# A change to a kernel

A Trainium2 kernel in raw Bass. Each change is traced through the code before it is run; then its result is given, and at the end why.

## The inputs

The reference program's inputs, by name, type and shape:

~~~text
L0_attn_x: float32 [1, 2048, 128]
L0_attn_W_in: float32 [2564, 128]
L0_attn_dw_weight: float32 [256, 4]
L0_attn_dw_bias: float32 [256]
L0_attn_W_out: float32 [128, 256]
L0_attn_skip: float32 [256]
L0_attn_dt_bias: float32 [4]
L0_attn_theta_raw: float32 [4, 128]
L0_attn_k_raw: float32 [4, 128]
L0_ffn_router_w: float32 [128, 8]
L0_ffn_router_b: float32 [8]
L0_ffn_sw1: float32 [128, 256]
L0_ffn_sb1: float32 [256]
L0_ffn_sw2: float32 [256, 128]
L0_ffn_sb2: float32 [128]
L0_ffn_rw1: float32 [8, 128, 256]
L0_ffn_rb1: float32 [8, 256]
L0_ffn_rw2: float32 [8, 256, 128]
L0_ffn_rb2: float32 [8, 128]
~~~

## The kernel

This version passes the check below. Parts that the changes do not touch are left out, as marked.

~~~python
from contextlib import ExitStack
import concourse.bass as bass
from concourse import mybir
F32 = mybir.dt.float32
ALU = mybir.AluOpType
ACT = mybir.ActivationFunctionType
AX = mybir.AxisListType
T, DM = 2048, 128
NH, HD, NS = 4, 64, 128
DI = NH * HD
TAPS = 4
NE, NX, HF = 8, 9, 256
TS = 128
GT = 4
NT, NG = T // TS, T // (TS * GT)
KP = GT * NH
GC = GT * TS
SL = TS + 1
MID = TS // 2
PC = KP * SL
DT_MIN, DT_MAX = 1e-4, 0.1
E_MAX = 0.11
PI = 3.141592653589793
K_MAX = 0.5
EPS_LN, EPS_L2 = 1e-5, 1e-8
HALO = TAPS - 1
COL_Z, COL_U, COL_DT, COL_BC = 0, DI, 2 * DI, 2 * DI + NH
DS = MID // 2
SKIP_SLOT, EXPERT_SLOT, EXPERT_SLOTS, FILL_SLOT = 8, 9, 6, 43
MAT_OPS = 14
ROUTER_STAGES = 8
STEP_OPS = 2 * DS
UNITS = tuple((g, 0, GT) for g in range(NG - 1)) + ((NG - 1, 0, GT // 2), (NG - 1, GT // 2, GT))
EARLY, LAST = NG - 1, NG
ST = 4 * KP * 2
RING, CHUNK = 16, 8
CHUNKS = DS // CHUNK
CONV_AFTER = ((0, 3), (1, 6), (2, 8), (3, 8))
FILLS = ((0, 16), (16, 8), (24, 8))
FILL_OPS = 8 * len(FILLS)
PRODUCTS, COPIES, SUMS, NORMS, NORMS_C, TAIL, TAIL_T, OUT = 1, 2, 0, 2, 4, 4, 6, 7
MASK, UBAR, GATES, TILE_OUT, STATE_SUM, STATE = 2, 3, 5, 6, 7, 3
MID_STEPS = KP + OUT + 1
A_STATS, A_XN, A_XNT = KP - 2, KP - 1, KP
STEPS_OF = (MID_STEPS,) * (NG - 1) + (KP + 1,)
END = NT - 1
TURNED = NH * END
L_U, L_Z, L_US = KP + 4, KP + 4, KP + 6
P_FIRST = (KP + 1, KP + 2)
F_INV, F_BETA, F_DEN, F_ALPHA = KP + 2, KP + 3, KP + 3, KP + 4
(F_STATS, F_XN, F_XNT, F_LOGITS, F_EXP, F_LOG1P, F_ROWS, F_BCAST, F_LOG, F_SCAN, F_CENTRE) = (
    1, 2, 3, 5, 6, 7, 8, 9, 13, 15, 17)
def due(g, k, lag):
    c, r = divmod(k - lag - (NH - 1), NH)
    return [GT * g + c] if r == 0 and 0 <= c < GT else []
def view(t, offset, *dims):
    full = t[:]
    return bass.AP(tensor=full.tensor, offset=full.offset + offset,
                   ap=[list(full.ap[0])] + [[s, n] for s, n in dims])
def build(nc, x, w_inT, dw_wT, dw_bT, w_outT, skipT_in, dt_bias, theta_rawT, k_rawT,
          router_w, router_b, sw1, sb1T, sw2, sb2, rw1, rb1T, rw2, rb2, out):
    ctx = ExitStack()
    with ctx:
        def sb(name, *shape, dtype=F32):
            return ctx.enter_context(nc.sbuf_tensor(name, list(shape), dtype))
        def sem(name):
            return ctx.enter_context(nc.semaphore(name))
# ... lines 68 to 79 left out
        w1 = sb("w1", DM, NX, HF)
        b1 = sb("b1", 128, NX, 2)
        w2 = sb("w2", 128, NX, 2, DM)
        b2 = sb("b2", NX, DM)
        ident = sb("ident", 128, 128)
        before = sb("before", 128, NE, NE)
        causal = sb("causal", TS, TS)
        ones = sb("ones", 128, 1)
        keep = sb("keep", NS, KP * MID)
        eps_l2 = sb("eps_l2", 128, 1)
        mhalf = sb("mhalf", 128, 8)
        xr = [sb(f"xr{i}", 128, GT, DM) for i in range(3)]
        xn = sb("xn", 128, GT, DM)
# ... lines 93 to 100 left out
        DTN = 1
# ... lines 102 to 106 left out
        start = sb("start", NS, ST)
        tp = sb("tp", NS, 2 * ST)
        tf = [sb(f"tf{i}", 128, GT * NE * NE) for i in range(2)]
        dtr = tf[1][0:KP, 0:TS]
        lraw, lx, le, lp0, lp1 = (tf[0][:, i * KP:(i + 1) * KP] for i in range(5))
        lp = [lp0, lp1]
        sqs = sb("sqs", NS, 2 * 4 * TS)
        squares = lambda t, i: t[:, i * 4 * TS:(i + 1) * 4 * TS].rearrange("p (j t) -> p j t", j=4)
        sq = [squares(sqs, 0), squares(sqs, 1), squares(hist, 0), squares(hist, 1), squares(hist, 2)]
        NSQ = len(sq)
        mm = [sb(f"mm{i}", NS, 4, 2, TS) for i in range(2)]
        big = sb("big", 128, 16 * 2 * TS)
        part = lambda i: big[:, i * 2 * TS:(i + 1) * 2 * TS].rearrange("p (i t) -> p i t", i=2)
        wt = [part(i) for i in range(8)]
        vt = [sb(f"vt{i}", NS, 2, TS) for i in range(2)]
        vts = [part(8 + i) for i in range(8)]
        gtm = sb("gtm", TS, 8 * TS)
        gts = [gtm[:, i * TS:(i + 1) * TS] for i in range(8)]
        rrow = sb("rrow", 128, 2, TS)
        nsq = sb("nsq", 128, 2, NH)
        rinv = sb("rinv", 128, 2, NH)
        rcb = sb("rcb", 128, 2, TS)
        gate = [sb(f"gate{i}", 128, 2, TS) for i in range(2)]
        rts = sb("rts", 128, 2, 2, NS)
# ... lines 131 to 147 left out
        einv = sb("einv", 128, GT)
        cmp, tie = (t[:].rearrange("p (c e j) -> p c e j", c=GT, e=NE) for t in tf)
        rank = sb("rank", 128, GT, NE)
        selw = sb("selw", 128, GT, NE)
        w9 = sb("w9", 128, GT, NX)
        w9T = x1[0:NX].rearrange("p i d -> p (i d)")
        hh = [t[:].rearrange("p (i t) -> p i t", i=2) for t in (gtm, sqs)]
        hh_half = [t.rearrange("p (i t) -> p i t", i=2) for t in (hist[:, 3 * 4 * TS:4 * 4 * TS], sqs[:, 4 * TS:8 * TS])]
        def bank(name):
            return ctx.enter_context(nc.psum_tensor(name, [128, 512], F32))
        BC = [bank("BC0"), bank("BC1")]
        GV = [bank("GV0"), bank("GV1")]
        G_COLS, V_COLS = slice(0, TS), slice(TS, 3 * TS)
        RR = bank("RR")
        OO = bank("OO")
        YY = [RR, OO]
        HB = [bank("HB0"), bank("HB1")]
# ... lines 165 to 176 left out
        inv_den, beta_done = sem("inv_den"), sem("beta_done")
        mat_p, mat_d, mat_e, step, conv, fill = (sem(s) for s in ("mat_p", "mat_d", "mat_e", "step", "conv", "fill"))
        bc_ready, sq_done, vc_done, mul_done, wv_done = (sem(s) for s in
            ("bc_ready", "sq_done", "vc_done", "mul_done", "wv_done"))
        gv_done, gm_done, vt_done, ub_done, gate_done = (sem(s) for s in
            ("gv_done", "gm_done", "vt_done", "ub_done", "gate_done"))
        r_done, tail_done, rts_done, rt_done, z_done, y1_done, op_done, x2_done, xi_done = (sem(s) for s in
            ("r_done", "tail_done", "rts_done", "rt_done", "z_done", "y1_done", "op_done", "x2_done",
             "xi_done"))
        router_d = sem("router_d")
        lg_c, el_done, w9_done, y_ready, acc = (sem(s) for s in ("lg_c", "el_done", "w9_done", "y_ready", "acc"))
        dve_chain, pool_chain = sem("dve_chain"), sem("pool_chain")
        def coef2(f, kind, second):
            slot = MID + 1 + second if f else MID - second
            return view(ab, kind * PC + slot, (SL, KP), (2 if f else -2, DS))
        c1 = lambda f, second: coef2(f, 1 - f, second)
        c2 = lambda f, second: coef2(f, f, second)
        def entry(f, row, operand):
            comp = lambda role: f if role == "x" else 1 - f
            return view(big, ((2 * f + comp(operand)) * 2 + comp(row)) * DS * KP, (DS, KP), (1, DS))
        scr = lambda f, i: view(mm[f], i * DS * KP, (DS, KP), (1, DS))
        scr_x = lambda f: view(hist, f * DS * KP, (DS, KP), (1, DS))
        def fill_part(fill_op, scratch, i0, n, part):
            row = lambda f, comp, out: view(pr, comp * 2 * PC + (MID + 2 * i0 + out if f else MID - 2 * i0 - out),
                                            (SL, 2 * KP), (2 if f else -2, n))
            coef = lambda f, kind: view(ab, kind * PC + (MID + 1 + 2 * i0 if f else MID - 2 * i0),
                                        (SL, KP), (0, 2), (2 if f else -2, n))
            tmp = lambda f: view(scratch[f], 0, (n, 2 * KP), (1, n))
            what, f = divmod(part, 2)
            if what == 0:
                fill_op(tmp(f), coef(f, 1 - f), row(f, 1 - f, 0), ALU.mult)
            if what == 1:
                fill_op(row(f, f, 1), row(f, f, 0), tmp(f), ALU.subtract)
            if what == 2:
                fill_op(tmp(f), coef(f, f), row(f, f, 1), ALU.mult)
            if what == 3:
                fill_op(row(f, 1 - f, 1), row(f, 1 - f, 0), tmp(f), ALU.add)
        den_of = lambda h: view(lden, h * MID, (NH * MID, GT), (KP * MID, 2), (1, MID))
        powers = lambda o: view(de, o, (MID + 1, 2), (SL, KP), (1, MID))
# ... lines 216 to 218 left out
        def ln_index(kind, g):
            if kind == LN1:
                return max(2 * g - 1, 0)
            return 2 * g + 2 if g < NG - 1 else NG + g
# ... lines 223 to 226 left out
        USE = {}
        def plan(*name):
            USE[name] = len(USE)
        def plan_early(g, k):
            if k == F_XNT:
                plan("xnT", g)
            if k == F_LOGITS:
                plan("logits", g)
            if k == F_ROWS:
                plan("rows", g)
            if 0 <= k - F_BCAST < NH:
                plan("bcast", g, k - F_BCAST)
# ... lines 239 to 290 left out
            def dma_x(g):
                if g >= 3:
                    sp.wait_ge(st_out, 16 * (g - 2))
                sp.dma_start(xr[g % 3][:], xv[g]).then_inc(ld_x[g], 16)
# ... lines 295 to 324 left out
        LD_S, LD_U, LD_W, LD_F = 3 * 16, 2 * 16, 4 * 16, 11 * 16
        @block.tensor
        def _(pe):
            uses = [0]
            def h_bank(*name):
                n = USE[name]
                assert n == uses[0]
                uses[0] += 1
                if n >= 2:
                    pe.wait_ge(h_free, n - 1)
                return HB[n % 2]
            def norm_T(kind, g):
                pe.wait_ge(ln_xn, ln_index(kind, g) + 1)
                hb = h_bank("xnT" if kind == LN1 else "xnT2", g)
                for c in range(*(UNITS[g][1:] if kind == LN2 else (0, GT))):
                    last = pe.transpose(hb[:, c * TS:(c + 1) * TS], xn[:, c, :], ident[:])
                last.then_inc(h_ready, 1)
# ... lines 342 to 388 left out
            def router(u):
                pe.wait_ge(h_free, h_read_of("xnT2", u))
                hb = h_bank("router", u)
                for c in range(*UNITS[u][1:]):
                    last = pe.matmul(hb[:, NE * c:NE * c + NE], xnT2[:, c * TS:(c + 1) * TS], rw[:],
                                     start=True, stop=True)
                last.then_inc(h_ready, 1)
            def router_T(u):
                pe.wait_ge(w9_done, u + 1)
                hb = h_bank("w9T", u)
                for c in range(*UNITS[u][1:]):
                    last = pe.transpose(hb[0:NX, c * TS:(c + 1) * TS], w9[:, c, :], ident[:])
                last.then_inc(h_ready, 1)
            def hidden(u, e):
# ... lines 403 to 407 left out
                else:
                    hb = h_bank("hidden", u, e)
                    if e == 0:
                        pe.wait_ge(h_free, h_read_of("xnT2", u))
                    cols = slice(UNITS[u][1] * TS, UNITS[u][2] * TS)
                    for i in range(2):
                        last = pe.matmul(hb[:, i * 2 * TS:(i + 1) * 2 * TS], w1[:, e, i * 128:(i + 1) * 128],
                                         xnT2[:, cols], start=True, stop=True)
                    last.then_inc(h_ready, 1)
            def expert_out(u, e):
                pe.wait_ge(h_free, h_read_of("hidden", u, e, 1) if whole(u) else h_read_of("hidden", u, e))
                g, c0, c1 = UNITS[u]
                n = u * NX + e
                h = hh_of(u, n)
                if e >= 2:
                    pe.wait_ge(acc, acc_before(u, e - 1))
                elif u == EARLY:
                    pe.wait_ge(gm_done, NT * NH)
                    pe.wait_ge(vt_done, TURNED)
                yb = banks_of(u)[n % 2]
                for c in range(c0, c1):
                    to = slice((c - c0) * TS, (c - c0 + 1) * TS)
                    for i in range(2):
                        last = pe.matmul(yb[:, to], h[:, i, to], w2[:, e, i, :],
                                         start=(i == 0), stop=(i == 1 and e != NE))
                    if e == NE:
                        last = pe.matmul(yb[:, to], w9T[:, c * TS:(c + 1) * TS], b2[:], start=False, stop=True)
                last.then_inc(y_ready, 1)
            def proj(q):
                g, k = divmod(q, KP)
                c, h = divmod(k, NH)
                if q >= 2:
                    pe.wait_ge(mul_done, q - 1)
                b = BC[q % 2]
                xt = xnTs[g % 2][:, HALO + c * TS:HALO + (c + 1) * TS]
                for j in range(4):
                    col = COL_BC + h * 4 * NS + (0, 2, 1, 3)[j] * NS
                    last = pe.matmul(b[:, j * TS:(j + 1) * TS], winT[:, col:col + NS], xt, start=True, stop=True)
                last.then_inc(bc_ready, 1)
            def sums(tile):
                q = NH * tile
                hb = h_bank("sums", tile)
                pe.wait_ge(sq_done, q + NH)
                for i in range(2):
                    for h in range(NH):
                        last = pe.matmul(hb[32 * h:32 * h + 1, 0:2 * TS], ones[:],
                                         sq[(q + h) % NSQ][:, 2 * i:2 * i + 2, :], start=(i == 0), stop=(i == 1))
                last.then_inc(h_ready, 1)
            def gv(q):
                v, w, b = vt[q % 2], wt[q % 8], GV[q % 2]
                pe.wait_ge(wv_done, q + 1)
                if q >= 2:
                    pe.wait_ge(gm_done, q - 1)
                    pe.wait_ge(vt_done, min(q - 1, TURNED))
                for i in range(2):
                    last = pe.matmul(b[:, G_COLS], v[:, i, :], w[:, i, :], start=(i == 0), stop=(i == 1))
                if q < TURNED:
                    for i in range(2):
                        last = pe.transpose(b[:, TS * (1 + i):TS * (2 + i)], v[:, i, :], ident[:])
                last.then_inc(gv_done, 1)
            def norms_back(tile):
                pe.wait_ge(h_free, h_read_of("sums", tile))
                hb = h_bank("norms", tile)
                for i in range(2):
                    last = pe.transpose(hb[:, i * TS:(i + 1) * TS], rrow[:, i, :], ident[:])
                last.then_inc(h_ready, 1)
            def norms_C(tile):
                pe.wait_ge(inv_done, tile + 1)
                hb = h_bank("normsC", tile)
                for h in range(NH):
                    last = pe.matmul(hb[h % 2 * HD:(h % 2 + 1) * HD, h // 2 * TS:(h // 2 + 1) * TS],
                                     rinv[:, 1, h:h + 1].broadcast_to([128, HD]), ident[:], start=True, stop=True)
                last.then_inc(h_ready, 1)
            def tail(tile):
                pe.wait_ge(ub_done, tile + 1)
                pe.wait_ge(vt_done, min(NH * (tile + 1), TURNED))
                if tile:
                    pe.wait_ge(z_done, tile)
                    pe.wait_ge(acc, GT * NX * (tile // GT))
                u = ub[tile % 2]
                head = lambda h: slice(h * HD, (h + 1) * HD)
                rows = lambda h: slice((h % 2) * HD, (h % 2 + 1) * HD)
                if tile < END:
                    for h in range(NH):
                        last = pe.matmul(RR[rows(h), (h // 2) * 2 * NS:(h // 2 + 1) * 2 * NS], u[:, head(h)],
                                         vts[(NH * tile + h) % 8], start=True, stop=True)
                    last.then_inc(r_done, 1)
                pe.wait_ge(gm_done, NH * (tile + 1))
                pe.wait_ge(xi_done, tile + 1)
                if tile:
                    pe.wait_ge(x2_done, tile)
                for h0 in range(0, NH, 2):
                    for j in range(3):
                        for h in (h0, h0 + 1):
                            q = NH * tile + h
                            o = OO[rows(h), (h // 2) * TS:(h // 2 + 1) * TS]
                            if j == 0:
                                pe.matmul(o, u[:, head(h)], gts[q % 8][:], start=True, stop=False)
                            else:
                                last = pe.matmul(o, xi[tile % 2][:, j - 1, head(h)], wt[q % 8][:, j - 1, :],
                                                 start=False, stop=(j == 2))
                last.then_inc(tail_done, 1)
            def tail_T(tile):
                pe.wait_ge(rts_done, tile + 1)
                for i in range(2):
                    for j in range(2):
                        last = pe.transpose(RR[:, i * DI + j * 128:i * DI + (j + 1) * 128], rts[:, j, i, :], ident[:])
                last.then_inc(rt_done, 1)
            def op(tile):
                g, c = divmod(tile, GT)
                pe.wait_ge(skip_done, g + 1)
                pe.wait_ge(y1_done, tile + 1)
                for i in range(2):
                    pe.matmul(OO[:, 2 * TS:2 * TS + DM], uT[:, i, c * TS:(c + 1) * TS], woT[:, i, :],
                              start=(i == 0), stop=False)
                for i in range(2):
                    last = pe.matmul(OO[:, 2 * TS:2 * TS + DM], y1[tile % 2][:, i, :], woT[:, i, :],
                                     start=False, stop=(i == 1))
                last.then_inc(op_done, 1)
# ... lines 527 to 606 left out
        def _(act):
            uses = [0]
            def h_read(*name):
                n = USE[name]
                assert n == uses[0]
                uses[0] += 1
                act.wait_ge(h_ready, n + 1)
                return HB[n % 2]
            by_tile = lambda t: t.rearrange("p (c t) -> p c t", c=GT)
            def front_early(g, k):
                if k == F_XNT:
                    hb = h_read("xnT", g)
                    xt = xnTs[g % 2]
                    if g:
                        act.wait_ge(h_free, h_read_of("xnT", g - 1))
                        act.activation(xt[:, 0:HALO], xnTs[(g - 1) % 2][:, GC:GC + HALO], ACT.Copy)
                    act.activation(xt[:, HALO:HALO + GC], hb[:], ACT.Copy).then_inc(h_free, 1)
                if k == F_LOGITS:
                    hb = h_read("logits", g)
                    act.activation(lraw, hb[:, 0:KP], ACT.Copy).then_inc(h_free, 1)
                if k == F_EXP:
                    act.wait_ge(dt_e, g + 1)
                    act.activation(le, lx, ACT.Exp).then_inc(dt_exp, 1)
                if k == F_ROWS:
                    hb = h_read("rows", g)
                    act.activation(dtr, hb[0:KP, 0:TS], ACT.Copy).then_inc(h_free, 1)
                if 0 <= k - F_BCAST < NH:
                    h = k - F_BCAST
                    hb = h_read("bcast", g, h)
                    if h == 0 and g:
                        act.wait_ge(de_done, g)
                        act.wait_ge(fill, FILL_OPS * g)
                    act.activation(den_of(h), hb[:].rearrange("p (c f t) -> p c f t", c=GT, f=2), ACT.Identity,
                                   bias=kvec[:, h:h + 1], scale=avec[:, h:h + 1])
# ... lines 641 to 645 left out
            def inverse_den(g):
                act.wait_ge(lcum, 2 * (g + 1))
                if g:
                    act.wait_ge(wv_done, KP * g)
                act.activation(powers(PC), logs, ACT.Exp, scale=-1.0).then_inc(inv_den, 1)
            def running_den(g):
                act.activation(powers(0), logs, ACT.Exp).then_inc(de_done, 1)
# ... lines 653 to 671 left out
            def convert(g, n):
                act.wait_ge(step, STEP_OPS * g + 2 * CHUNK * (n + 1))
                if g and n == 0:
                    act.wait_ge(mul_done, KP * g)
                    act.wait_ge(tr_done, g)
                for f in range(2):
                    slot = MID + (2 * CHUNK * n + 2 if f else -2 * CHUNK * n - 2)
                    last = act.activation(view(pr, slot, (SL, 4 * KP), (2 if f else -2, CHUNK)),
                                          view(hist, n * CHUNK % RING * ST + f * 4 * KP, (1, 4 * KP), (ST, CHUNK)),
                                          ACT.Copy)
                last.then_inc(conv, 1)
            def pair(q):
                act.wait_ge(bc_ready, q + 1)
                if q and q % KP == 0:
                    act.wait_ge(y_ready, NX * (q // KP))
                b = BC[q % 2]
                if q >= NSQ:
                    act.wait_ge(h_ready, h_read_of("sums", (q - NSQ) // NH))
                if q % KP == 0:
                    act.wait_ge(conv, CHUNKS * (q // KP + 1))
                act.activation(sq[q % NSQ], b[:].rearrange("p (j t) -> p j t", j=4), ACT.Square).then_inc(sq_done, 1)
            def vt_copy(q):
                act.wait_ge(gv_done, q + 1)
                if q >= 8:
                    act.wait_ge(tail_done, (q - 8) // NH + 1)
                act.activation(vts[q % 8][:], GV[q % 2][:, V_COLS].rearrange("p (i n) -> p i n", i=2), ACT.Copy)\
                    .then_inc(vt_done, 1)
            def sums_copy(tile):
                hb = h_read("sums", tile)
                if tile:
                    act.wait_ge(h_free, h_read_of("norms", tile - 1))
                act.activation(rrow[:], hb[:, 0:2 * TS].rearrange("p (j t) -> p j t", j=2), ACT.Copy)\
                    .then_inc(h_free, 1)
            def norms_copy(tile):
                hb = h_read("norms", tile)
                if tile:
                    act.wait_ge(inv_done, tile)
                act.activation(nsq[:], view(hb, 0, (TS, 2), (32, NH)), ACT.Identity, bias=eps_l2[:]).then_inc(h_free, 1)
            def norms_C_copy(tile):
                hb = h_read("normsC", tile)
                if tile:
                    act.wait_ge(gate_done, tile)
                act.activation(rcb[:], hb[:, 0:2 * TS].rearrange("p (i t) -> p i t", i=2), ACT.Copy)\
                    .then_inc(h_free, 1)
            def rts_copy(tile):
                act.wait_ge(r_done, tile + 1)
                if tile:
                    act.wait_ge(rt_done, tile)
                act.activation(rts[:], RR[:].rearrange("p (j i n) -> p j i n", j=2, i=2), ACT.Copy)\
                    .then_inc(rts_done, 1)
            def norm2(u):
                hb = h_read("xnT2", u)
                g, c0, c1 = UNITS[u]
                if 0 < u < LAST:
                    act.wait_ge(y_ready, NX * u)
                act.activation(xnT2[:, c0 * TS:c1 * TS], hb[:, c0 * TS:c1 * TS], ACT.Copy).then_inc(h_free, 1)
            def router_read(u):
                hb = h_read("router", u)
                g, c0, c1 = UNITS[u]
                act.activation(lg[:, c0:c1], hb[:, c0 * NE:c1 * NE].rearrange("p (c e) -> p c e", e=NE), ACT.Copy)\
                    .then_inc(h_free, 1)
            def router_exp(u):
                g, c0, c1 = UNITS[u]
                act.wait_ge(lg_c, u + 1)
                act.activation(el[:, c0:c1], ls[:, c0:c1], ACT.Exp).then_inc(el_done, 1)
            def router_T(u):
                hb = h_read("w9T", u)
                cols = slice(UNITS[u][1] * TS, UNITS[u][2] * TS)
                act.activation(w9T[:, cols], hb[0:NX, cols], ACT.Copy).then_inc(h_free, 1)
            def gelus(u, e):
                n = u * NX + e
# ... lines 743 to 769 left out
            for g in range(NG):
                for k in range(STEPS_OF[g]):
                    if k < KP:
                        pair(KP * g + k)
                        if KP * g + k == NT * NH - 1:
                            act.preload_act_table_set("natural_log_exp_and_others")
                    if 0 <= k - COPIES < KP and KP * g + k - COPIES < TURNED:
                        vt_copy(KP * g + k - COPIES)
                    for tile in due(g, k - 1, NORMS):
                        norms_copy(tile)
                    for tile in due(g, k - 1, NORMS_C):
                        norms_C_copy(tile)
                    for tile in due(g, k - 1, SUMS):
# ... lines 783 to 803 left out
                        gelus(g, e)
                        if e == 0:
                            router_exp(g)
                        for n, last in CONV_AFTER:
                            if e == last:
                                convert(g + 1, n)
            norm2(EARLY)
            norms_copy(END)
            router_read(EARLY)
            router_exp(EARLY)
            act.preload_act_table_set("gelu_and_others")
            norms_C_copy(END)
            for e in range(NX):
# ... lines 817 to 830 left out
        def _(dve):
            chain = [0]
            def link(ins):
                chain[0] += 1
                ins.then_inc(dve_chain, 1)
                dve.wait_ge(dve_chain, chain[0])
            def norm_stats(kind, u):
                g, c0, c1 = UNITS[u] if kind == LN2 else (u, 0, GT)
                xg = xr[g % 3]
                if kind == LN1:
                    dve.wait_ge(ld_x[g], 16)
                for c in range(GT) if kind == LN1 else (c1 - 1,):
                    last = dve.bn_stats(stats[:, c, :], xg[:, c, :])
                link(last)
                for c in range(c0, c1):
                    last = dve.bn_aggr(mv[:, c, :], stats[:, c, :])
                link(last)
                dve.tensor_scalar(mv[:, c0:c1, 1], mv[:, c0:c1, 1], EPS_LN, None, ALU.add).then_inc(ln_var, 1)
# ... lines 849 to 863 left out
            def front_early(g, k):
# ... lines 865 to 868 left out
                if k == F_EXP:
                    dve.wait_ge(h_free, h_read_of("logits", g))
                    link(dve.tensor_tensor(lx.rearrange("p (c h) -> p c h", c=GT),
                                           lraw.rearrange("p (c h) -> p c h", c=GT),
                                           view(dtbb, 0, (0, GT), (1, NH)), ALU.add))
                    dve.tensor_scalar(lx, lx, 0.0, None, ALU.min).then_inc(dt_e, 1)
                if k == F_LOG1P:
                    dve.wait_ge(dt_exp, g + 1)
# ... lines 877 to 882 left out
                    if g >= 2:
                        dve.wait_ge(ub_done, GT * (g - 1))
                    dve.tensor_scalar(dtts[g % 2][:], lp[0], DT_MIN, DT_MAX, ALU.max, ALU.min).then_inc(dt_done, 1)
                if 1 <= k - F_BCAST < 1 + NH:
                    h = k - F_BCAST - 1
# ... lines 888 to 896 left out
            def beta(g):
                dve.wait_ge(inv_den, g + 1)
                dve.tensor_tensor(view(ab, PC + 1, (SL, KP), (1, TS)), view(de, PC + 1, (SL, KP), (1, TS)),
                                  view(ab, DTN, (SL, KP), (1, TS)), ALU.mult).then_inc(beta_done, 1)
            def alpha(g):
                dve.wait_ge(beta_done, g + 1)
                dve.wait_ge(de_done, g + 1)
                for h in range(NH):
                    last = dve.scalar_tensor_tensor(out=view(ab, h * SL + 1, (NH * SL, GT), (1, TS)),
                                                    in0=view(de, h * SL, (NH * SL, GT), (1, TS)),
                                                    scalar=avec[:, h:h + 1],
                                                    in1=view(ab, DTN + h * SL, (NH * SL, GT), (1, TS)),
                                                    op0=ALU.mult, op1=ALU.mult)
                last.then_inc(ab_done, 1)
            W0 = 2 * PC
            issued = [0]
            def step_op(*args):
                if issued[0]:
                    dve.wait_ge(step, issued[0])
                dve.tensor_tensor(*args).then_inc(step, 1)
                issued[0] += 1
            def identity_states():
                for op in range(2):
                    for col in range(2):
                        one = 1.0 if op == col else 0.0
                        dve.memset(view(start, 2 * KP * op + col, (4 * KP, 2), (2, KP)), one)
                        last = dve.memset(view(pr, W0 * op + SL * col + MID, (2 * SL, KP), (1, 1)), one)
                return last
            def matrices(g, part):
                def after(n):
                    dve.wait_ge(mat_d, MAT_OPS * g + n)
                if part == 0:
                    dve.wait_ge(ab_done, g + 1)
                    if g:
                        dve.wait_ge(wv_done, KP * g)
                        dve.wait_ge(h_ready, h_read_of("sums", GT * g - 1))
                    for f in range(2):
                        dve.tensor_tensor(scr(f, 0), c1(f, 0), c2(f, 0), ALU.mult).then_inc(mat_d, 1)
                    dve.tensor_tensor(scr_x(1), c1(1, 1), c2(1, 0), ALU.mult).then_inc(mat_d, 1)
                if part == 1:
                    for f in range(2):
                        after(1 + f)
                        dve.tensor_scalar(scr(f, 1), scr(f, 0), -1.0, 1.0, ALU.mult, ALU.add).then_inc(mat_d, 1)
                    after(3)
                    dve.tensor_scalar(entry(1, "x", "x"), scr_x(1), -1.0, 1.0, ALU.mult, ALU.add).then_inc(mat_d, 1)
                    for f in range(2):
                        after(4 + f)
                        dve.tensor_tensor(scr(f, 0), c1(f, 1), scr(f, 1), ALU.mult).then_inc(mat_d, 1)
                    after(6)
                    dve.tensor_tensor(scr_x(1), c2(1, 1), entry(1, "x", "x"), ALU.mult).then_inc(mat_d, 1)
                if part == 2:
                    for f in range(2):
                        after(7 + f)
                        dve.scalar_tensor_tensor(out=entry(f, "x", "v"), in0=scr(f, 0), scalar=-1.0, in1=c1(f, 0),
                                                 op0=ALU.mult, op1=ALU.subtract).then_inc(mat_d, 1)
                    after(9)
                    dve.tensor_tensor(entry(1, "v", "x"), c2(1, 0), scr_x(1), ALU.add).then_inc(mat_d, 1)
                    for f in range(2):
                        after(10 + f)
                        dve.tensor_tensor(scr(f, 0), c2(f, 1), entry(f, "x", "v"), ALU.mult).then_inc(mat_d, 1)
                    for f in range(2):
                        after(13 + f)
                        dve.tensor_tensor(entry(f, "v", "v"), scr(f, 1), scr(f, 0), ALU.add).then_inc(mat_e, 1)
                    after(MAT_OPS)
                    dve.wait_ge(mat_e, 2 * (g + 1))
                    dve.wait_ge(mat_p, g + 1)
            def step_products(i):
                now = (i - 1) % RING * ST if i else 0
                step_op(view(tp, 0, (2 * KP, 8), (1, 2 * KP)), view(big, i, (DS, 8 * KP), (0, 2)),
                        view(hist if i else start, now, (2 * KP, 4), (0, 2), (1, 2 * KP)), ALU.mult)
            def step_sums(g, i):
                if i >= RING and i % CHUNK == 0:
                    dve.wait_ge(conv, CHUNKS * g + (i - RING) // CHUNK + 1)
                step_op(view(hist, i % RING * ST, (4 * KP, 2), (1, 4 * KP)),
                        view(tp, 0, (8 * KP, 2), (1, 4 * KP)),
                        view(tp, 4 * KP, (8 * KP, 2), (1, 4 * KP)), ALU.add)
            filled = [0]
            def fill_op(*args):
                if filled[0] >= 2:
                    dve.wait_ge(fill, filled[0] - 1)
                dve.tensor_tensor(*args).then_inc(fill, 1)
                filled[0] += 1
            def skip_gate(g):
                if g == 0:
                    dve.wait_ge(ld_w, LD_W)
                dve.wait_ge(h_free, h_read_of("us", g, 1))
                for i in range(2):
                    last = dve.scalar_tensor_tensor(out=uT[:, i, :], in0=uT[:, i, :], scalar=skipT[:, i:i + 1],
                                                    in1=szT[:, i, :], op0=ALU.mult, op1=ALU.mult)
                last.then_inc(skip_done, 1)
            def pair(q):
                o = (q % KP) * SL
                dve.wait_ge(sq_done, q + 1)
                v = view(BC[q % 2], 2 * TS, (TS, 2), (1, TS))
                dve.tensor_tensor(v, v, view(de, o, (PC + 1, 2), (1, TS)), ALU.mult).then_inc(vc_done, 1)
            def causal_g(q):
                dve.wait_ge(gv_done, q + 1)
                dve.wait_ge(vt_done, min(q + 1, TURNED))
                if q >= 8:
                    dve.wait_ge(tail_done, (q - 8) // NH + 1)
                dve.tensor_tensor(gts[q % 8], GV[q % 2][:, G_COLS], causal[:], ALU.mult).then_inc(gm_done, 1)
            def products(q):
                o = (q % KP) * 2 * SL
                if q >= 2:
                    dve.wait_ge(wv_done, q - 1)
                dve.wait_ge(vc_done, q + 1)
                m, y = mm[q % 2], BC[q % 2]
                dve.tensor_tensor(m[:, 0:2], view(y, TS, (TS, 2), (0, 2), (1, TS)),
                                  view(pr, o + 1, (-1, 2), (SL, 2), (1, TS)), ALU.mult)
                dve.tensor_tensor(m[:, 2:4], view(y, 0, (3 * TS, 2), (0, 2), (1, TS)),
                                  view(pr, W0 + o + 1, (0, 2), (SL, 2), (1, TS)), ALU.mult).then_inc(mul_done, 1)
            def state_sum(tile):
                dve.wait_ge(rt_done, tile + 1)
                if tile:
                    dve.wait_ge(xi_done, tile + 1)
                dve.tensor_tensor(zz[:], xi[tile % 2][:], RR[:].rearrange("p (i d) -> p i d", i=2), ALU.add)\
                    .then_inc(z_done, 1)
            def state(tile):
                k = NH * (tile % GT)
                dve.wait_ge(tr_done, tile // GT + 1)
                dve.wait_ge(z_done, tile)
                pick = lambda col: view(tr, col * 2 * KP + k, (KP, 2), (1, NH), (0, HD))
                full = lambda t: t[:].rearrange("p i (h d) -> p i h d", h=NH)
                dve.tensor_tensor(full(x1), pick(0), view(zz, 0, (0, 2), (HD, NH), (1, HD)), ALU.mult)
                dve.tensor_tensor(full(x2), pick(1), view(zz, DI, (0, 2), (HD, NH), (1, HD)), ALU.mult)\
                    .then_inc(x_done, 1)
                dve.wait_ge(x_done, tile)
                dve.tensor_tensor(xi[tile % 2][:], x1[:], x2[:], ALU.add).then_inc(xi_done, 1)
            def tile_out(tile):
                dve.wait_ge(tail_done, tile + 1)
                dve.wait_ge(gate_done, tile + 1)
                if tile >= 2:
                    dve.wait_ge(op_done, tile - 1)
                dve.tensor_tensor(y1[tile % 2][:], OO[:, 0:2 * TS].rearrange("p (i t) -> p i t", i=2),
                                  gate[tile % 2][:], ALU.mult).then_inc(y1_done, 1)
            def residual(tile):
                dve.wait_ge(op_done, tile + 1)
                xg = xr[(tile // GT) % 3][:, tile % GT, :]
                dve.tensor_tensor(xg, OO[:, 2 * TS:2 * TS + DM], xg, ALU.add).then_inc(x2_done, 1)
                g, c = divmod(tile, GT)
                if c and (g, c) != UNITS[LAST][:2]:
                    dve.wait_ge(x2_done, tile)
                    dve.bn_stats(stats[:, c - 1, :], xr[(tile // GT) % 3][:, c - 1, :])
            def router_max(u):
                g, c0, c1 = UNITS[u]
                at, n = slice(c0, c1), c1 - c0
                dve.wait_ge(h_free, h_read_of("router", u))
                link(dve.tensor_tensor(lg[:, at], lg[:, at], view(rb, 0, (0, n), (1, NE)), ALU.add))
                link(dve.tensor_reduce(lm[:, at], lg[:, at], AX.X, ALU.max))
                dve.tensor_tensor(ls[:, at], lg[:, at], view(lm, c0, (1, n), (0, NE)), ALU.subtract).then_inc(lg_c, 1)
# ... lines 1047 to 1091 left out
            def add_half(u, e):
                for c in range(*UNITS[u][1:]):
                    add_expert(u, e, c)
# ... lines 1095 to 1136 left out
            for g in range(NG):
# ... lines 1138 to 1142 left out
                for i0, n in FILLS[1:]:
                    dve.wait_ge(conv, CHUNKS * g + (i0 + n) // CHUNK)
                    for part in range(8):
                        fill_part(fill_op, mm, i0, n, part)
                dve.wait_ge(fill, FILL_OPS * (g + 1))
                for k in range(STEPS_OF[g]):
                    for tile in due(g, k, STATE_SUM):
# ... lines 1150 to 1153 left out
                    for tile in due(g, k, OUT):
                        residual(tile)
                    for tile in due(g, k, TILE_OUT):
                        tile_out(tile)
                    if k < KP:
                        products(KP * g + k)
                    if 0 <= k - MASK < KP:
                        causal_g(KP * g + k - MASK)
                    for tile in due(g, k, STATE):
                        if tile:
                            state(tile)
                    if g + 1 < NG:
                        front_early(g + 1, k)
                        if k == F_BETA:
# ... lines 1168 to 1179 left out
                    state_sum(GT * (g + 1) - 1)
                    matrices(g + 1, 0)
                    norm_apply(LN2, g)
                    matrices(g + 1, 1)
                    router_max(g)
                    matrices(g + 1, 2)
            causal_g(NT * NH - 1)
            tile_out(END - 1)
            state_sum(END - 1)
            router_max(EARLY)
            state(END)
            residual(END - 1)
            tile_out(END)
            for stage in range(ROUTER_STAGES):
                router_stage(EARLY, stage)
            residual(END)
            dve.wait_ge(x2_done, NT)
            norm_stats(LN2, LAST)
            add_half(EARLY, 0)
# ... lines 1199 to 1211 left out
        def _(pool):
            chain = [0]
            def link(ins):
                chain[0] += 1
                ins.then_inc(pool_chain, 1)
                pool.wait_ge(pool_chain, chain[0])
            def rstd_of(n, c0=0, c1=GT):
                pool.wait_ge(ln_var, n + 1)
                if n:
                    pool.wait_ge(ln_xn, n)
                pool.tensor_tensor(rstd[:, c0:c1], mv[:, c0:c1, 1], mhalf[:, c0:c1], ALU.pow).then_inc(ln_rstd, 1)
            def crossings(g):
                p, d = pr, de
                W0 = 2 * PC
                if g:
                    link(pool.tensor_copy(edge[:, :, 0:NH], edge[:, :, KP:KP + NH]))
                pool.tensor_copy(edge[:, 0:2, NH:], view(p, TS, (SL, 2), (2 * SL, KP)))
                link(pool.tensor_tensor(edge[:, 2:4, NH:], view(p, W0 + TS, (SL, 2), (2 * SL, KP)),
                                        view(d, PC + TS, (0, 2), (SL, KP)), ALU.mult))
                link(pool.tensor_tensor(ew[:], edge[:, 2:4, 0:KP], view(d, 0, (0, 2), (SL, KP)), ALU.mult))
                first = lambda o: view(p, o, (0, 2), (2 * SL, KP))
                y = edge[:, 0:2, 0:KP]
                pool.tensor_tensor(tra[:, 0], first(W0 + SL), y, ALU.mult)
                pool.tensor_tensor(tra[:, 1], first(SL), ew[:], ALU.mult)
                pool.tensor_tensor(tra[:, 2], first(0), ew[:], ALU.mult)
                link(pool.tensor_tensor(tra[:, 3], first(W0), y, ALU.mult))
                pool.tensor_tensor(tr[:, :, 0, :], tra[:, 0], tra[:, 1], ALU.subtract)
                pool.tensor_tensor(tr[:, :, 1, :], tra[:, 2], tra[:, 3], ALU.subtract).then_inc(tr_done, 1)
            def wv(q):
                pool.wait_ge(mul_done, q + 1)
                if q >= 8:
                    pool.wait_ge(tail_done, (q - 8) // NH + 1)
                m = mm[q % 2]
                pool.tensor_tensor(wt[q % 8][:], m[:, 0], m[:, 3], ALU.add)
                if q >= 2:
                    pool.wait_ge(gv_done, q - 1)
                pool.tensor_tensor(vt[q % 2][:], view(m, 5 * TS, (-3 * TS, 2), (1, TS)),
                                   view(m, 3 * TS, (TS, 2), (1, TS)), ALU.subtract).then_inc(wv_done, 1)
            def matrices(g):
                pool.wait_ge(ab_done, g + 1)
                if g:
                    pool.wait_ge(h_ready, h_read_of("sums", GT * g - 1))
                link(pool.tensor_tensor(scr_x(0), c1(0, 1), c2(0, 0), ALU.mult))
                link(pool.tensor_scalar(entry(0, "x", "x"), scr_x(0), -1.0, 1.0, ALU.mult, ALU.add))
                link(pool.tensor_tensor(scr_x(0), c2(0, 1), entry(0, "x", "x"), ALU.mult))
                pool.tensor_tensor(entry(0, "v", "x"), c2(0, 0), scr_x(0), ALU.add).then_inc(mat_p, 1)
            def ubar(tile):
                g, c = divmod(tile, GT)
                pool.wait_ge(h_free, h_read_of("norms", tile))
                pool.tensor_tensor(rinv[:].rearrange("p i h -> p (i h)"), nsq[:].rearrange("p i h -> p (i h)"),
                                   mhalf[:], ALU.pow).then_inc(inv_done, 1)
                pool.wait_ge(inv_done, tile + 1)
                link(pool.tensor_tensor(du[:], rinv[:, 0, :], dtts[g % 2][:, NH * c:NH * c + NH], ALU.mult))
                if tile >= 2:
                    pool.wait_ge(tail_done, tile - 1)
                pool.tensor_tensor(ub[tile % 2][:].rearrange("p (h d) -> p h d", h=NH),
                                   us[:, c, :].rearrange("p (h d) -> p h d", h=NH),
                                   view(du, 0, (1, NH), (0, HD)), ALU.mult).then_inc(ub_done, 1)
            def gates(tile):
                c = tile % GT
                pool.wait_ge(h_free, h_read_of("normsC", tile))
                if tile >= 2:
                    pool.wait_ge(y1_done, tile - 1)
                pool.tensor_tensor(gate[tile % 2][:], rcb[:], szT[:, :, c * TS:(c + 1) * TS], ALU.mult)\
                    .then_inc(gate_done, 1)
            pool.memset(xi[0][:], 0.0).then_inc(xi_done, 1)
            pool.memset(edge[:], 0.0)
            pool.memset(ident[:], 0.0)
            pool.memset(causal[:], 1.0)
            link(pool.memset(before[:], 1.0))
            pool.affine_select(out=causal[:], in_=causal[:], compare_op=ALU.is_ge, fill=0.0, base=0,
                               pattern=[[1, TS]], channel_multiplier=-1)
            pool.affine_select(out=ident[:], in_=ident[:], compare_op=ALU.not_equal, fill=1.0, base=0,
                               pattern=[[-1, 128]], channel_multiplier=1)
            link(pool.affine_select(out=before[:], in_=before[:], compare_op=ALU.is_gt, fill=0.0, base=0,
                                    pattern=[[1, NE], [-1, NE]], channel_multiplier=0))
            pool.wait_ge(cst, 1)
            pool.memset(ew[:], 0.0).then_inc(cst_g, 1)
            rstd_of(0)
            matrices(0)
            for g in range(NG):
                for k in range(MID_STEPS):
                    for tile in due(g, k, UBAR):
                        ubar(tile)
                    for tile in due(g, k, GATES):
                        gates(tile)
                    if k == 1:
                        crossings(g)
                    if g == NG - 1 and k == A_XN:
                        rstd_of(ln_index(LN2, EARLY), *UNITS[EARLY][1:])
                    if k < KP:
                        wv(KP * g + k)
                    if g + 1 < NG and k == F_STATS:
                        rstd_of(ln_index(LN1, g + 1))
                if g + 1 < NG:
                    matrices(g + 1)
                    rstd_of(ln_index(LN2, g))
            rstd_of(ln_index(LN2, LAST), *UNITS[LAST][1:])
def kernel(**inputs):
# ... lines 1311 to 1326 left out
    for name, v in laid.items():
        v = np.ascontiguousarray(v)
        arrays[f"in_{name}"] = v
        args[name] = nc.dram_tensor(f"in_{name}", v.shape, mybir.dt.from_np(v.dtype), kind="ExternalInput").ap()
    args["out"] = nc.dram_tensor("out_0", (1, T, DM), F32, kind="ExternalOutput").ap()
# ... lines 1332 to 1335 left out
~~~

## The check

Each version is built for the chip and then run in the instruction-level simulator with its race detector on. The run must end, and the outputs must be finite and agree with the reference within bounds. A version can fail by a data race, a semaphore race, a deadlock, NaN or inf, wrong values, a read of memory that it has not written, or a refusal by the build. The simulator fills memory that was never written with NaN and refuses most reads of bytes that still belong to an earlier tile.

## Change 1, to the kernel above

~~~diff
--- before.py
+++ after.py
@@ -83,7 +83,6 @@
         b2 = sb("b2", NX, DM)
         ident = sb("ident", 128, 128)
         before = sb("before", 128, NE, NE)
-        causal = sb("causal", TS, TS)
         ones = sb("ones", 128, 1)
         keep = sb("keep", NS, KP * MID)
         eps_l2 = sb("eps_l2", 128, 1)
@@ -115,13 +114,14 @@
         sq = [squares(sqs, 0), squares(sqs, 1), squares(hist, 0), squares(hist, 1), squares(hist, 2)]
         NSQ = len(sq)
         mm = [sb(f"mm{i}", NS, 4, 2, TS) for i in range(2)]
-        big = sb("big", 128, 16 * 2 * TS)
+        wide = sb("wide", 128, (16 * 2 + 8) * TS)
+        big = wide[:, 0:16 * 2 * TS]
         part = lambda i: big[:, i * 2 * TS:(i + 1) * 2 * TS].rearrange("p (i t) -> p i t", i=2)
         wt = [part(i) for i in range(8)]
         vt = [sb(f"vt{i}", NS, 2, TS) for i in range(2)]
-        vts = [part(8 + i) for i in range(8)]
-        gtm = sb("gtm", TS, 8 * TS)
-        gts = [gtm[:, i * TS:(i + 1) * TS] for i in range(8)]
+        gvs = [wide[:, (16 + 3 * i) * TS:(19 + 3 * i) * TS] for i in range(8)]
+        gts = [t[:, 0:TS] for t in gvs]
+        vts = [t[:, TS:3 * TS].rearrange("p (i n) -> p i n", i=2) for t in gvs]
         rrow = sb("rrow", 128, 2, TS)
         nsq = sb("nsq", 128, 2, NH)
         rinv = sb("rinv", 128, 2, NH)
@@ -151,7 +151,7 @@
         selw = sb("selw", 128, GT, NE)
         w9 = sb("w9", 128, GT, NX)
         w9T = x1[0:NX].rearrange("p i d -> p (i d)")
-        hh = [t[:].rearrange("p (i t) -> p i t", i=2) for t in (gtm, sqs)]
+        hh = [t[:].rearrange("p (i t) -> p i t", i=2) for t in (wide[:, 32 * TS:40 * TS], sqs)]
         hh_half = [t.rearrange("p (i t) -> p i t", i=2) for t in (hist[:, 3 * 4 * TS:4 * 4 * TS], sqs[:, 4 * TS:8 * TS])]
         def bank(name):
             return ctx.enter_context(nc.psum_tensor(name, [128, 512], F32))
@@ -193,7 +193,7 @@
         c2 = lambda f, second: coef2(f, f, second)
         def entry(f, row, operand):
             comp = lambda role: f if role == "x" else 1 - f
-            return view(big, ((2 * f + comp(operand)) * 2 + comp(row)) * DS * KP, (DS, KP), (1, DS))
+            return view(wide, ((2 * f + comp(operand)) * 2 + comp(row)) * DS * KP, (DS, KP), (1, DS))
         scr = lambda f, i: view(mm[f], i * DS * KP, (DS, KP), (1, DS))
         scr_x = lambda f: view(hist, f * DS * KP, (DS, KP), (1, DS))
         def fill_part(fill_op, scratch, i0, n, part):
@@ -422,8 +422,7 @@
                 if e >= 2:
                     pe.wait_ge(acc, acc_before(u, e - 1))
                 elif u == EARLY:
-                    pe.wait_ge(gm_done, NT * NH)
-                    pe.wait_ge(vt_done, TURNED)
+                    pe.wait_ge(vt_done, NT * NH)
                 yb = banks_of(u)[n % 2]
                 for c in range(c0, c1):
                     to = slice((c - c0) * TS, (c - c0 + 1) * TS)
@@ -457,8 +456,7 @@
                 v, w, b = vt[q % 2], wt[q % 8], GV[q % 2]
                 pe.wait_ge(wv_done, q + 1)
                 if q >= 2:
-                    pe.wait_ge(gm_done, q - 1)
-                    pe.wait_ge(vt_done, min(q - 1, TURNED))
+                    pe.wait_ge(vt_done, q - 1)
                 for i in range(2):
                     last = pe.matmul(b[:, G_COLS], v[:, i, :], w[:, i, :], start=(i == 0), stop=(i == 1))
                 if q < TURNED:
@@ -480,7 +478,7 @@
                 last.then_inc(h_ready, 1)
             def tail(tile):
                 pe.wait_ge(ub_done, tile + 1)
-                pe.wait_ge(vt_done, min(NH * (tile + 1), TURNED))
+                pe.wait_ge(vt_done, NH * (tile + 1))
                 if tile:
                     pe.wait_ge(z_done, tile)
                     pe.wait_ge(acc, GT * NX * (tile // GT))
@@ -694,8 +692,8 @@
                 act.wait_ge(gv_done, q + 1)
                 if q >= 8:
                     act.wait_ge(tail_done, (q - 8) // NH + 1)
-                act.activation(vts[q % 8][:], GV[q % 2][:, V_COLS].rearrange("p (i n) -> p i n", i=2), ACT.Copy)\
-                    .then_inc(vt_done, 1)
+                cols = 3 * TS if q < TURNED else TS
+                act.activation(gvs[q % 8][:, 0:cols], GV[q % 2][:, 0:cols], ACT.Copy).then_inc(vt_done, 1)
             def sums_copy(tile):
                 hb = h_read("sums", tile)
                 if tile:
@@ -773,7 +771,7 @@
                         pair(KP * g + k)
                         if KP * g + k == NT * NH - 1:
                             act.preload_act_table_set("natural_log_exp_and_others")
-                    if 0 <= k - COPIES < KP and KP * g + k - COPIES < TURNED:
+                    if 0 <= k - COPIES < KP:
                         vt_copy(KP * g + k - COPIES)
                     for tile in due(g, k - 1, NORMS):
                         norms_copy(tile)
@@ -807,6 +805,7 @@
                         for n, last in CONV_AFTER:
                             if e == last:
                                 convert(g + 1, n)
+            vt_copy(NT * NH - 1)
             norm2(EARLY)
             norms_copy(END)
             router_read(EARLY)
@@ -962,7 +961,7 @@
                     dve.wait_ge(mat_p, g + 1)
             def step_products(i):
                 now = (i - 1) % RING * ST if i else 0
-                step_op(view(tp, 0, (2 * KP, 8), (1, 2 * KP)), view(big, i, (DS, 8 * KP), (0, 2)),
+                step_op(view(tp, 0, (2 * KP, 8), (1, 2 * KP)), view(wide, i, (DS, 8 * KP), (0, 2)),
                         view(hist if i else start, now, (2 * KP, 4), (0, 2), (1, 2 * KP)), ALU.mult)
             def step_sums(g, i):
                 if i >= RING and i % CHUNK == 0:
@@ -989,12 +988,6 @@
                 dve.wait_ge(sq_done, q + 1)
                 v = view(BC[q % 2], 2 * TS, (TS, 2), (1, TS))
                 dve.tensor_tensor(v, v, view(de, o, (PC + 1, 2), (1, TS)), ALU.mult).then_inc(vc_done, 1)
-            def causal_g(q):
-                dve.wait_ge(gv_done, q + 1)
-                dve.wait_ge(vt_done, min(q + 1, TURNED))
-                if q >= 8:
-                    dve.wait_ge(tail_done, (q - 8) // NH + 1)
-                dve.tensor_tensor(gts[q % 8], GV[q % 2][:, G_COLS], causal[:], ALU.mult).then_inc(gm_done, 1)
             def products(q):
                 o = (q % KP) * 2 * SL
                 if q >= 2:
@@ -1157,8 +1150,6 @@
                         tile_out(tile)
                     if k < KP:
                         products(KP * g + k)
-                    if 0 <= k - MASK < KP:
-                        causal_g(KP * g + k - MASK)
                     for tile in due(g, k, STATE):
                         if tile:
                             state(tile)
@@ -1183,7 +1174,6 @@
                     matrices(g + 1, 1)
                     router_max(g)
                     matrices(g + 1, 2)
-            causal_g(NT * NH - 1)
             tile_out(END - 1)
             state_sum(END - 1)
             router_max(EARLY)
@@ -1255,6 +1245,10 @@
                 link(pool.tensor_scalar(entry(0, "x", "x"), scr_x(0), -1.0, 1.0, ALU.mult, ALU.add))
                 link(pool.tensor_tensor(scr_x(0), c2(0, 1), entry(0, "x", "x"), ALU.mult))
                 pool.tensor_tensor(entry(0, "v", "x"), c2(0, 0), scr_x(0), ALU.add).then_inc(mat_p, 1)
+            def causal_g(q):
+                pool.wait_ge(vt_done, q + 1)
+                pool.affine_select(out=gts[q % 8], in_=gts[q % 8], compare_op=ALU.is_ge, fill=0.0, base=0,
+                                   pattern=[[1, TS]], channel_multiplier=-1).then_inc(gm_done, 1)
             def ubar(tile):
                 g, c = divmod(tile, GT)
                 pool.wait_ge(h_free, h_read_of("norms", tile))
@@ -1277,10 +1271,7 @@
             pool.memset(xi[0][:], 0.0).then_inc(xi_done, 1)
             pool.memset(edge[:], 0.0)
             pool.memset(ident[:], 0.0)
-            pool.memset(causal[:], 1.0)
             link(pool.memset(before[:], 1.0))
-            pool.affine_select(out=causal[:], in_=causal[:], compare_op=ALU.is_ge, fill=0.0, base=0,
-                               pattern=[[1, TS]], channel_multiplier=-1)
             pool.affine_select(out=ident[:], in_=ident[:], compare_op=ALU.not_equal, fill=1.0, base=0,
                                pattern=[[-1, 128]], channel_multiplier=1)
             link(pool.affine_select(out=before[:], in_=before[:], compare_op=ALU.is_gt, fill=0.0, base=0,
@@ -1301,6 +1292,8 @@
                         rstd_of(ln_index(LN2, EARLY), *UNITS[EARLY][1:])
                     if k < KP:
                         wv(KP * g + k)
+                    if 0 <= k - MASK < KP:
+                        causal_g(KP * g + k - MASK)
                     if g + 1 < NG and k == F_STATS:
                         rstd_of(ln_index(LN1, g + 1))
                 if g + 1 < NG:
~~~

### Trace

1. Hunks in order.
- The `causal` buffer goes (512 B per partition).
- `big` (4096 words) and `gtm` (1024 words) become one tensor `wide`, 40·128 = 5120 words. `big` is its first 4096 words. Slot i of `gvs` covers columns (16+3i)·TS to (19+3i)·TS: `gts` the first TS, `vts` the next 2·TS.
- `hh[0]` becomes `wide[:, 32*TS:40*TS]`.
- `entry` views `wide`.
- `expert_out` and `gv` drop `gm_done` and wait on `vt_done`; `tail` drops `min(..., TURNED)`.
- `vt_copy` copies G with V, or G alone from q = 60. It runs for every q, with q = 63 after the loop.
- `step_products` views `wide`.
- `causal_g` leaves DVE (definition, loop call, final call) and becomes an in-place Pool `affine_select`. The memset and select that built `causal` go.

2. Addresses. `entry` has indices 0 to 7, each DS·KP = 32·16 = 512 words, so matrices occupy words 0 to 4095. Slots run 0: 2048–2431, 5: 3968–4351, 7: 4736–5119. `hh[0]` is 4096–5119, 1024 words as before. It is disjoint from the matrices but overlaps the V of slot 5 and all of slots 6 and 7. `gts` of slots 0 to 5 now also lie in matrix bytes. Both overlaps are followed below. Space: `gtm`'s 4096 B move into `wide` and `causal`'s 512 B go, so use falls. `view(wide, ...)` takes its partition step from `wide`'s own 5120-word row.

3. Do values survive? `vt_copy(0)` reads GV0 columns 0 to 383: G by matmul, V by two transposes, all before `gv_done`. For q = 60 to 63 the transposes are skipped and `cols` is TS, so unwritten V columns are not read. `tail(15)` skips its R block under `if tile < END`, so stale V is not used. The old mask kept t − p ≥ 0; the new select uses the same pattern, multiplier and fill on G itself. The operand is fp32 in SBUF, so the Trainium skill's ban on GPSIMD in PSUM is respected: ACT does the PSUM read.

4. Is Pool's select ordered on both sides? `pool.wait_ge(vt_done, q + 1)` follows ACT's write of that slot. `tail` waits `gm_done` ≥ NH·(tile+1) before reading `gts`, and only Pool now increments `gm_done`. The R matmuls wait on `vt_done` and stand ahead of the `gm_done` wait, but read `vts`, columns TS to 3·TS, while Pool writes 0 to TS. No bytes are shared.

5. Slot reuse: `vt_copy(8)` writes slot 0 after `tail_done` ≥ 1. `tail(0)` read both G and V, and waited for `gm_done` 4, so the old Pool write is covered too. The increment rides its last O matmul; the skill's TensorE page says MATMULs complete in program order, so the R reads are covered. Middle: q = 37 waits (29//4)+1 = 8, which is tile 7 with q = 28 to 31, including q = 29 in slot 5. Last: q = 63 waits 14, tile 13 with q = 52 to 55. All close.

6. GV bank reuse without `gm_done`: `gv(q)` waits `vt_done` ≥ q − 1, hence `vt_copy(q-2)`, the only remaining reader of that bank. For q = 63 this is 62, which is reachable. EARLY's experts 0 and 1 wait 64. If `banks_of` gives them GV, both G copies are finished. DVE no longer touches G in these banks, so no DVE read is left unguarded.

7. Can `matrices(g + 1)` overwrite live `gts`? DVE's `residual` for c = 3 is due at k = 3 + 7 + 12 = 22, within the 24 steps. It waits `op_done` of the group's last tile. `op` follows `y1_done`, thus `tile_out` and `tail_done`, and that tail needed `gm_done` for the whole group. PE reads, ACT copies and Pool selects are therefore behind DVE's entries. Pool's own `matrices` writes entries 0 and 1, words 0 to 1023, which are `wt` bytes and outside `gvs`.

8. The opposite direction: does `vt_copy(16)` overwrite matrices still being stepped? It needs `gv_done` 17, hence `wv_done` 17 and `mul_done` 17. `products(16)` is issued after the steps, fills and the wait on `fill`; the step chain has each operation wait for the preceding one. The last `step_products` is complete. This closes for groups 1 to 3 alike.

9. `hh[0]`: parts of `gelus`, `hidden` and `between` are left out. Even so, its input chain for a whole unit goes through `xnT2`, normalised from the residuals of the group, hence after all its tails, by step 7. Next group's ACT writes to slots 5 to 7 come after `pair(KP*(g+1))`, which waits `y_ready` ≥ NX·(g+1); PE has then finished reading the hidden values. The half-unit buffers shown are in `hist` and `sqs`, not in `wide`.

10. Does Pool now wait in a circle? Pool at step k issues `wv(q)`, then `causal_g(q-2)`. That needs `vt_copy(q-2)`, then `gv(q-2)`, then `wv(q-2)`, two Pool steps earlier. ACT reaches it after `pair(q)`; `proj(q)` needs `mul_done` q − 1, meaning `products(q-2)`, which needs `wv(q-4)`. No edge goes to a later Pool instruction. At k = 6, `ubar(0)` stands ahead of `wv(6)` and waits ACT's `norms_copy(0)`; that follows `vt_copy(4)`, which needs `wv(4)`. At k = 8, `gates(0)` needs `norms_C_copy(0)` after `vt_copy(6)`, which needs `wv(6)`. `tail(0)` for `wv(8)` needs `causal_g(3)`, issued at k = 5. All earlier.

11. The end. ACT's last group has 17 steps: k = 16 gives `vt_copy(62)`, and the added call gives 63. Pool has 24 steps, so `causal_g(63)` is issued at k = 17. At k = 16 `gates(14)` needs ACT's `norms_C_copy(14)`, after `vt_copy(62)`, fed by `wv(62)`: fine. `vt_copy(63)` now precedes `norm2(EARLY)`. Could PE require `norm2` before `gv(63)`? PE's main loop is left out. ACT's order reads `norms(END)` between `xnT2` and `router`, and that entry is due at k = 17, after the 17 steps; `gv`, at lag PRODUCTS = 1, would be at k = 16. `norm_T` itself waits `ln_xn`, whose Pool part `rstd_of` precedes `wv(63)`. No printed cycle. `tail(15)` waits `vt_done` 64 and `gm_done` 64; both are reached.

12. Removed DVE waits. DVE's remaining writes keep their own: `products` waits `wv_done`, `tile_out` waits `tail_done`, and `matrices` waits `wv_done` and `h_ready` besides step 7's residual. Pool's setup: `link(pool.memset(before[:], 1.0))` remains after the `ident` memset, so the later selects keep their order; no printed line still uses `causal`.

13. Every traced hazard closes. The riskiest new access is the masked G lying in `wide`, shared with the matrices and `hh[0]`. `dve.wait_ge(op_done, tile + 1)` in `residual` closes the matrix side in step 7's direction, and `act.wait_ge(y_ready, NX * (q // KP))` in `pair` keeps the next group's slot writes behind the reads of the hidden values; the opposite directions rest on the chains of steps 8 and 9. What is left is the unseen order in PE's loop and the hidden gelu lines. The forecast is a pass.

Verdict before the run: it passes the check (chance of passing: 86 in 100).

### Result

The version passed the check. It also gave the right result on a Trainium2 chip.

## Why change 1 passed

A near version was refused by the build:

~~~text
ValueError: I-6045 (InstTensorTensor): ins[0], tensor 'GV0', is in PSUM, which the Pool engine (nc.gpsimd) cannot read or write, and the compiler refuses it. Issue this instruction on nc.vector or nc.scalar, or give it a tensor in SBUF
  line 1331, in kernel: build(nc, **args)
  line 1202, in build: @block.gpsimd
  line 1300, in _: causal_g(KP * g + k - MASK)
  line 1254, in causal_g: pool.tensor_tensor(gts[q % 8], GV[q % 2][:, G_COLS], causal[:], ALU.mult).then_inc(gm_done, 1)
~~~

From that version to this one (the hunks that bear on the fault; 8 others are left out):

~~~diff
--- before.py
+++ after.py
@@ -116,11 +115,12 @@
         NSQ = len(sq)
         mm = [sb(f"mm{i}", NS, 4, 2, TS) for i in range(2)]
-        big = sb("big", 128, 16 * 2 * TS)
+        wide = sb("wide", 128, (16 * 2 + 8) * TS)
+        big = wide[:, 0:16 * 2 * TS]
         part = lambda i: big[:, i * 2 * TS:(i + 1) * 2 * TS].rearrange("p (i t) -> p i t", i=2)
         wt = [part(i) for i in range(8)]
         vt = [sb(f"vt{i}", NS, 2, TS) for i in range(2)]
-        vts = [part(8 + i) for i in range(8)]
-        gtm = sb("gtm", TS, 8 * TS)
-        gts = [gtm[:, i * TS:(i + 1) * TS] for i in range(8)]
+        gvs = [wide[:, (16 + 3 * i) * TS:(19 + 3 * i) * TS] for i in range(8)]
+        gts = [t[:, 0:TS] for t in gvs]
+        vts = [t[:, TS:3 * TS].rearrange("p (i n) -> p i n", i=2) for t in gvs]
         rrow = sb("rrow", 128, 2, TS)
         nsq = sb("nsq", 128, 2, NH)
@@ -458,6 +457,5 @@
                 pe.wait_ge(wv_done, q + 1)
                 if q >= 2:
-                    pe.wait_ge(gm_done, q - 1)
-                    pe.wait_ge(vt_done, min(q - 1, TURNED))
+                    pe.wait_ge(vt_done, q - 1)
                 for i in range(2):
                     last = pe.matmul(b[:, G_COLS], v[:, i, :], w[:, i, :], start=(i == 0), stop=(i == 1))
@@ -695,6 +693,6 @@
                 if q >= 8:
                     act.wait_ge(tail_done, (q - 8) // NH + 1)
-                act.activation(vts[q % 8][:], GV[q % 2][:, V_COLS].rearrange("p (i n) -> p i n", i=2), ACT.Copy)\
-                    .then_inc(vt_done, 1)
+                cols = 3 * TS if q < TURNED else TS
+                act.activation(gvs[q % 8][:, 0:cols], GV[q % 2][:, 0:cols], ACT.Copy).then_inc(vt_done, 1)
             def sums_copy(tile):
                 hb = h_read("sums", tile)
@@ -774,5 +772,5 @@
                         if KP * g + k == NT * NH - 1:
                             act.preload_act_table_set("natural_log_exp_and_others")
-                    if 0 <= k - COPIES < KP and KP * g + k - COPIES < TURNED:
+                    if 0 <= k - COPIES < KP:
                         vt_copy(KP * g + k - COPIES)
                     for tile in due(g, k - 1, NORMS):
@@ -808,4 +806,5 @@
                             if e == last:
                                 convert(g + 1, n)
+            vt_copy(NT * NH - 1)
             norm2(EARLY)
             norms_copy(END)
@@ -1248,9 +1247,7 @@
                 pool.tensor_tensor(entry(0, "v", "x"), c2(0, 0), scr_x(0), ALU.add).then_inc(mat_p, 1)
             def causal_g(q):
-                pool.wait_ge(gv_done, q + 1)
-                pool.wait_ge(vt_done, min(q + 1, TURNED))
-                if q >= 8:
-                    pool.wait_ge(tail_done, (q - 8) // NH + 1)
-                pool.tensor_tensor(gts[q % 8], GV[q % 2][:, G_COLS], causal[:], ALU.mult).then_inc(gm_done, 1)
+                pool.wait_ge(vt_done, q + 1)
+                pool.affine_select(out=gts[q % 8], in_=gts[q % 8], compare_op=ALU.is_ge, fill=0.0, base=0,
+                                   pattern=[[1, TS]], channel_multiplier=-1).then_inc(gm_done, 1)
             def ubar(tile):
                 g, c = divmod(tile, GT)
~~~

The easiest place to break was the move of the causal mask from DVE to Pool, because G comes from `gv` in PSUM bank `GV0` or `GV1`. The near version moved the old `tensor_tensor` unchanged, so its input stayed `GV[q % 2][:, G_COLS]`. The build refused that: "tensor 'GV0', is in PSUM, which the Pool engine (nc.gpsimd) cannot read or write". The message states the rule, and the Trainium skill's PSUM page agrees.

Here ACT carries G out with V: `act.activation(gvs[q % 8][:, 0:cols], GV[q % 2][:, 0:cols], ACT.Copy).then_inc(vt_done, 1)`. Pool then masks SBUF in place, `out=gts[q % 8], in_=gts[q % 8]`, after `pool.wait_ge(vt_done, q + 1)`.

`vt_done` now covers both reads of the bank, so `pe.wait_ge(vt_done, q - 1)` in `gv` suffices. V stops at `TURNED` = 60, while G must be copied for all 64 q. The loop therefore drops its `TURNED` test, `vt_copy(NT * NH - 1)` is added, and `cols` shrinks to `TS` from q = 60. `tail` still waits for `gm_done`, so PE reads only masked G. Slot reuse is held by `act.wait_ge(tail_done, (q - 8) // NH + 1)`.

The near version stopped at the build; its different Pool order of `causal_g` and `wv` was not run.

The trace in hindsight. The forecast was right. Step 3 decided it: "ACT does the PSUM read" is the very point on which the near version was refused. Steps 4 to 8 close the mask order, slot reuse, bank reuse and matrix overlap by printed lines. 

Step 9 rests partly on left-out lines, on `gelus`, `hidden` and `between`, and so does step 11, on PE's main loop, where the place of `gv(63)` and of `norms(END)` was inferred from the lags. The run ended with right values, so the feared circle in step 11 did not occur. The race detector reported nothing on the `hh[0]` overlap in step 9, and the chip run also gave the right result.

To carry over. When an operation on a matmul result moves to Pool, check that each operand is in SBUF. Then check that the engine now evacuating PSUM copies every index, with its semaphore covering both the bank's reuse and the moved operation.
